# A change to a kernel

A Trainium2 kernel in raw Bass. Each change is traced through the code before it is run; then its result is given, and at the end why.

## The inputs

The reference program's inputs, by name, type and shape:

~~~text
x: float32 [8, 256, 128]
ctx_2048: float32 [8, 1601, 256]
mask_BxS2_if0: int32 [8, 1601]
mask_BxS2_ik0: int32 [8, 1601]
L0_attn_Wk: float32 [32, 128]
L0_attn_Wv: float32 [32, 128]
L0_attn_Wq: float32 [32, 128]
L0_attn_Wo: float32 [128, 32]
L0_attn_ckw: float32 [32, 4]
L0_attn_ckb: float32 [32]
L0_attn_cvw: float32 [32, 4]
L0_attn_cvb: float32 [32]
L0_attn_cqw: float32 [32, 4]
L0_attn_cqb: float32 [32]
L0_attn_mW1: float32 [32, 32]
L0_attn_mW2: float32 [32, 32]
L0_attn_aW: float32 [32, 128]
L0_attn_ab: float32 [32]
L0_attn_eW: float32 [32, 128]
L0_attn_eb: float32 [32]
L0_attn_tW: float32 [32, 128]
L0_attn_tb: float32 [32]
L0_attn_norm_g: float32 [128]
L0_attn_gW: float32 [128, 128]
L0_attn_gb: float32 [128]
L0_xattn_W_in: float32 [128, 128]
L0_xattn_b_in: float32 [128]
L0_xattn_g_res: float32 [128]
L0_xattn_g_init: float32 [256]
L0_ffn_Wr: float32 [128, 64]
L0_ffn_br: float32 [64]
L0_ffn_Wup: float32 [64, 128, 32]
L0_ffn_bup: float32 [64, 32]
L0_ffn_Wgate: float32 [64, 128, 32]
L0_ffn_bgate: float32 [64, 32]
L0_ffn_Wdown: float32 [64, 32, 128]
L0_ffn_bdown: float32 [64, 128]
L1_attn_W_qkv: float32 [128, 384]
L1_attn_b_qkv: float32 [384]
L1_attn_W_out: float32 [128, 128]
L1_attn_b_out: float32 [128]
L1_xattn_Wq: float32 [128, 1024]
L1_xattn_Wkv: float32 [256, 2048]
L1_xattn_null_kv: float32 [2, 64]
L1_xattn_Wout: float32 [1024, 128]
L1_xattn_ln_scale: float32 [128]
L1_xattn_ln_bias: float32 [128]
L1_ffn_router_w: float32 [128, 16]
L1_ffn_router_b: float32 [16]
L1_ffn_w_gate: float32 [16, 128, 176]
L1_ffn_w_up: float32 [16, 128, 176]
L1_ffn_w_down: float32 [16, 176, 128]
L1_ffn_sw_gate: float32 [128, 176]
L1_ffn_sw_up: float32 [128, 176]
L1_ffn_sw_down: float32 [176, 128]
L2_attn_wq0: float32 [128, 128]
L2_attn_wq1: float32 [128, 128]
L2_attn_wk0: float32 [128, 128]
L2_attn_wk1: float32 [128, 128]
L2_attn_wv: float32 [128, 128]
L2_attn_wo: float32 [128, 128]
L2_attn_l0: float32 [8]
L2_attn_l1: float32 [8]
L2_attn_l2: float32 [8]
L2_attn_l3: float32 [8]
L2_attn_ln_w: float32 [16, 8]
L2_attn_ln_b: float32 [16, 8]
L2_xattn_b: float32 [1]
L2_ffn_slot_init: float32 [64, 128]
L2_ffn_w1: float32 [256, 64]
L2_ffn_b1: float32 [64]
L2_ffn_w2: float32 [64, 64]
L2_ffn_b2: float32 [64]
L2_ffn_tau: float32 [1]
L2_ffn_Wih: float32 [384, 128]
L2_ffn_Whh: float32 [384, 128]
L2_ffn_bih: float32 [384]
L2_ffn_bhh: float32 [384]
L2_ffn_wq: float32 [128, 32]
L2_ffn_bq: float32 [32]
L2_ffn_wk: float32 [128, 32]
L2_ffn_bk: float32 [32]
L2_ffn_wv: float32 [128, 128]
L2_ffn_bv: float32 [128]
L2_ffn_ln_g: float32 [128]
L2_ffn_ln_b: float32 [128]
L2_ffn_wvp: float32 [128, 128]
L2_ffn_bvp: float32 [128]
L2_ffn_wo: float32 [128, 128]
L2_ffn_bo: float32 [128]
L3_attn_W_attn: float32 [128, 384]
L3_attn_b_attn: float32 [384]
L3_attn_W_proj: float32 [128, 128]
L3_attn_b_proj: float32 [128]
L3_xattn_w_qkv: float32 [384, 128]
L3_xattn_w_proj: float32 [128, 128]
L3_xattn_b_proj: float32 [128]
L3_ffn_w_gate: float32 [384, 128]
L3_ffn_w_up: float32 [384, 128]
L3_ffn_w_down: float32 [128, 384]
~~~

## The kernel

This version passes the check below. Parts that the changes do not touch are left out, as marked.

~~~python
from contextlib import ExitStack
import concourse.bass as bass
from concourse import mybir
F32 = mybir.dt.float32
BF16 = mybir.dt.bfloat16
I32 = mybir.dt.int32
ALU = mybir.AluOpType
ACT = mybir.ActivationFunctionType
AX = mybir.AxisListType
P = 128
B = 8
S = 256
D = 128
T = B * S
NT = T // P
BT = S // P
BANK = 512
SC = 1601
# ... lines 19 to 24 left out
        self.eng, self.sem, self.n = eng, sem, 0
# ... lines 26 to 29 left out
class Env:
    def __init__(self, nc, dram, ctx):
        self.nc, self.dram = nc, dram
        self.ctx_parts = None
        self.x_tok = ctx.enter_context(nc.sbuf_tensor("x_tok", [P, NT, D], F32))
        self.x_feat = ctx.enter_context(nc.sbuf_tensor("x_feat", [P, T], F32))
        self.branch = ctx.enter_context(nc.sbuf_tensor("branch", [P, NT, D], F32))
        self.ident = ctx.enter_context(nc.sbuf_tensor("ident", [P, P], F32))
        self.ps = ctx.enter_context(nc.psum_tensor("ps", [P, 8, BANK], F32))
# ... lines 39 to 61 left out
        self.tile, self.at = tile, {}
        col = 0
        for name, rows, cols in pieces:
# ... lines 65 to 73 left out
        self.env, self.nc, self.ctx, self.name = env, env.nc, ctx, name
        self.sems = []
        ctx.callback(self.clear)
    def sb(self, name, shape, dt=F32):
        self.ctx.callback(self.env.release, self.env.top)
        return self.env.take(shape, dt)
# ... lines 80 to 89 left out
    x_tok, x_feat, ident, ps = env.x_tok, env.x_feat, env.ident, env.ps
    with ExitStack() as ctx:
        st = Stage(env, ctx, "load")
        x_loaded, ident_loaded, turned = st.sem("x_loaded"), st.sem("ident_loaded"), st.sem("turned")
# ... lines 94 to 112 left out
    x_tok, x_feat, branch, ident, ps = env.x_tok, env.x_feat, env.branch, env.ident, env.ps
    with ExitStack() as ctx:
        st = Stage(env, ctx, name)
# ... lines 116 to 119 left out
        dve_own, moments_ready, std_ready = st.sem("dve_own"), st.sem("moments_ready"), st.sem("std_ready")
        normed, turned, stored = st.sem("normed"), st.sem("turned"), st.sem("stored")
# ... lines 122 to 163 left out
LAYOUT = {}
STAGE_FUNCS = {}
EXTRA = {}
HM = 32
CH = 64
NCH = S // CH
# ... lines 170 to 192 left out
    ps, x_feat = env.ps, env.x_feat
    W = m["W"]
    with ExitStack() as ctx:
        st = Stage(env, ctx, "mem_in")
# ... lines 197 to 205 left out
        dve_own, act_own = st.sem("dve_own"), st.sem("act_own")
# ... lines 207 to 302 left out
    ps = env.ps
    W = m["W"]
    last = c == NCH - 1
    cut = lambda name: m[name][:, :].rearrange("p (b c t) -> p b c t", c=NCH, t=CH)[:, :, c, :]
    kT, v2T, qT, qA, qB, A, Bc = (cut(n) for n in ("kT", "v2T", "qT", "qA", "qB", "A", "Bc"))
    M, R, E = cut("M"), cut("R"), cut("E")
    bank = lambda n, rows=HM, w=CH: ps[0:rows, n, :].rearrange("p (b t) -> p b t", t=w)
    with ExitStack() as ctx:
        st = Stage(env, ctx, f"chunk{c}")
        feat = lambda n: st.sb(n, [HM, B, CH])
        sig, h0, tmp, dsilu, dp, da, h, hA, hB = (feat(n) for n in
                                                  ("sig", "h0", "tmp", "dsilu", "dp", "da", "h", "hA", "hB"))
# ... lines 315 to 326 left out
        turned, norm2_ready, norm_ready, cg_ready = st.sem("turned"), st.sem("norm2_ready"), st.sem("norm_ready"), st.sem("cg_ready")
        y_ready, ysig_ready, h_ready, g2_ready = st.sem("y_ready"), st.sem("ysig_ready"), st.sem("h_ready"), st.sem("g2_ready")
        gm2_ready, out_ready, cgw_ready, upd_ready = st.sem("gm2_ready"), st.sem("out_ready"), st.sem("cgw_ready"), st.sem("upd_ready")
        dve_own = st.sem("dve_own")
        block = st.block()
        ident = env.ident
# ... lines 333 to 450 left out
    ps = env.ps
    W = m["W"]
    with ExitStack() as ctx:
        st = Stage(env, ctx, "mem_out")
# ... lines 455 to 458 left out
        dve_own = st.sem("dve_own")
# ... lines 460 to 494 left out
        st = Stage(env, ctx, "mem")
# ... lines 496 to 537 left out
    ps, x_feat, x_tok, branch = env.ps, env.x_feat, env.x_tok, env.branch
    with ExitStack() as ctx:
        st = Stage(env, ctx, "depool")
# ... lines 541 to 695 left out
    same = half[:, None] == half[None, :]
# ... lines 697 to 706 left out
    nc, ps, x_feat, ident = env.nc, env.ps, env.x_feat, env.ident
    W = e["W"]
    with ExitStack() as ctx:
        st = Stage(env, ctx, "rank")
# ... lines 711 to 875 left out
    ps, x_feat, ident, branch = env.ps, env.x_feat, env.ident, env.branch
    W = e["W"]
    with ExitStack() as ctx:
        st = Stage(env, ctx, "mlp0")
# ... lines 880 to 886 left out
        y_ready, y_copied, turned = st.sem("y_ready"), st.sem("y_copied"), st.sem("turned")
# ... lines 888 to 945 left out
        st = Stage(env, ctx, "exp0")
# ... lines 947 to 971 left out
    ps, x_feat, ident, branch = env.ps, env.x_feat, env.ident, env.branch
    with ExitStack() as ctx:
        st = Stage(env, ctx, "linatt")
# ... lines 975 to 1095 left out
    ps, x_feat, ident = env.ps, env.x_feat, env.ident
    with ExitStack() as ctx:
        st = Stage(env, ctx, "route")
        buf = lambda n: st.sb(n, [P, NT, E1])
        prob, rest, eq, seen, m1, both, weight = (buf(n) for n in
                                                  ("prob", "rest", "eq", "seen", "m1", "both", "weight"))
# ... lines 1102 to 1171 left out
    ps, x_feat, ident, branch = env.ps, env.x_feat, env.ident, env.branch
# ... lines 1173 to 1179 left out
        st = Stage(env, ctx, "mlp1")
# ... lines 1181 to 1186 left out
        y_copied, turned = st.sem("y_copied"), st.sem("turned")
# ... lines 1188 to 1253 left out
    out, at = [], 0
# ... lines 1255 to 1259 left out
class LongAttention:
    def __init__(self, st, nk, tiles, vd, q_of, k_of, v_of, out_of, unroll, head_col=None, stack=None, values=None):
        self.rows = stack or P
        self.values = values
        self.unroll = unroll
        self.env, self.nc, self.ps = st.env, st.nc, st.env.ps
        self.nk, self.tiles, self.vd = nk, tiles, vd
        self.q_of, self.k_of, self.v_of, self.head_col, self.out_of = q_of, k_of, v_of, head_col, out_of
        self.groups = [tiles[i:i + 4] for i in range(0, len(tiles), 4)]
# ... lines 1269 to 1276 left out
        self.oT = st.sb("oT", [vd, 2, P])
# ... lines 1278 to 1282 left out
        self.oT_ready, self.back_turned = st.sem("oT_ready"), st.sem("back_turned")
# ... lines 1284 to 1290 left out
        qt = k % 2
# ... lines 1292 to 1298 left out
        qt = k % 2
# ... lines 1300 to 1302 left out
        lo, hi = self.half(c)
        for c0 in range(lo, hi, BANK):
# ... lines 1305 to 1309 left out
        qt = k % 2
# ... lines 1311 to 1313 left out
        for i, (c, rows) in enumerate(self.groups[g]):
# ... lines 1315 to 1317 left out
    def pe_values(self, pe, u, k, g):
        pe.wait_ge(self.even_copied if g % 2 == 0 else self.odd_copied, 2 * u + g // 2 + 2)
        if g == 0:
            pe.wait_ge(self.oT_ready, u + 3)
            if self.values is not None and k % 2 == 0:
                pe.wait_ge(self.values.ready, u // 2 + 1)
        for i, (c, rows) in enumerate(self.groups[g]):
# ... lines 1325 to 1332 left out
    def pe_back(self, pe, k):
        pe.transpose(self.ps[:, 7, 0:self.vd], self.oT[:, k % 2, :], self.env.ident[0:self.vd, 0:self.vd]
                     ).then_inc(self.back_turned, 1)
    def pe_rest(self, pe, u, k, ahead, before=True):
# ... lines 1337 to 1353 left out
    def act_exp(self, act, u, k):
        qt = k % 2
        act.wait_ge(self.max_ready, u + 1)
        act.wait_ge(self.t_ready, 4 * u + 4)
        for c in range(2):
            lo, hi = self.half(c)
# ... lines 1360 to 1365 left out
        for i, (c, rows) in enumerate(self.groups[g]):
# ... lines 1367 to 1370 left out
        for a, b, rows in spans:
# ... lines 1372 to 1382 left out
    def dve_max(self, dve, u, k, c):
        qt = k % 2
        dve.wait_ge(self.s_ready, 2 * u + c + 5)
        lo, hi = self.half(c)
# ... lines 1387 to 1395 left out
        qt = k % 2
# ... lines 1397 to 1402 left out
    def dve_take(self, dve, u, k):
        dve.wait_ge(self.odd_used, 2 * u + 3)
        dve.tensor_copy(self.oT[:, k % 2, :], self.ps[0:self.vd, 6, 0:P]).then_inc(self.oT_ready, 1)
    def dve_out(self, dve, u, k):
        qt = k % 2
        dve.wait_ge(self.back_turned, u + 1)
# ... lines 1409 to 1416 left out
    def run_pool(self, pool, heads, new_head=None):
# ... lines 1418 to 1427 left out
    def run_pe(self, pe, heads, new_head=None):
# ... lines 1429 to 1442 left out
        self.pe_back_wait(pe, 2 * heads - 1)
        self.pe_back(pe, 1)
    def run_act(self, act, heads, new_head=None):
# ... lines 1446 to 1463 left out
    def run_dve(self, dve, heads, new_head=None):
# ... lines 1465 to 1492 left out
class HeadValues:
    def __init__(self, st, att_tiles, vd, v, heads, n_full, rest):
        self.v, self.vd, self.heads, self.n_full, self.rest = v, vd, heads, n_full, rest
        self.slots = [st.sb(f"vh{k}", [P, att_tiles, vd]) for k in range(2)]
# ... lines 1497 to 1499 left out
    def copy(self, pool, h, j, att):
        pool.wait_ge(att.oT_ready, 2 * h + 1)
        src = self.v[:, bass.ds(h // self.heads % 2, 1), :, bass.ds(h % self.heads * self.vd, self.vd)]
        src = src.rearrange("p o t d -> p (o t) d")
        slot = self.slots[j % 2]
        ins = None
        for t0, t1, rows in spans_of(self.n_full, self.rest, self.slots[0].shape[1]):
# ... lines 1507 to 1513 left out
PARTS = 3
TERMS = ((0, 0), (1, 0), (0, 1), (2, 0), (1, 1), (0, 2))
GROUP = 8
def split_to_dram(env, name, chunks, rows, cols, stores, source=None, load=None):
    with ExitStack() as ctx:
        st = Stage(env, ctx, name)
        held = st.sb("held", [rows, 2, cols]) if load else None
        rest = st.sb("rest", [rows, 2, cols])
# ... lines 1522 to 1529 left out
        def _(sp):
            def fetch(i):
                if load and i < chunks:
                    if i >= 2:
                        sp.wait_ge(rest_ready, i - 1)
                    sp.dma_start(held[:, i % 2, :], load(i)).then_inc(loaded[i % 2], 16)
# ... lines 1536 to 1541 left out
            for n in range(min(chunks, 2)):
                sp.wait_ge(stored[n], 48 * ((chunks - n + 1) // 2))
        @block.scalar
        def _(act):
            for i in range(chunks):
# ... lines 1547 to 1552 left out
                act.activation(part[:, i % 2, 1, :], rest[:, i % 2, :], ACT.Copy).then_inc(mid_ready, 1)
        @block.vector
        def _(dve):
            for i in range(chunks):
# ... lines 1557 to 1559 left out
                dve.tensor_tensor(rest[:, i % 2, :], x_of(i), part[:, i % 2, 0, :], ALU.subtract).then_inc(rest_ready, 1)
# ... lines 1561 to 1563 left out
def split_context(env):
    if env.ctx_parts is not None:
        return
    env.ctx_parts = env.nc.dram_tensor("ctx_parts", (PARTS, B, D, SC), BF16, kind="Internal").ap()
    split_to_dram(env, "split_ctx", B, D, SC, lambda i, n: env.ctx_parts[n, i, :, :],
                  load=lambda i: env.dram["ctx_feat"][i, 0:D, :])
def load_stack(sp, sem, dst, hd, side, source):
    for r, pair in enumerate(TERMS):
        sp.dma_start(dst[r * hd:(r + 1) * hd], source(pair[side]).rearrange("(h d) s -> d h s", d=hd)).then_inc(sem, 16)
def load_lane(sp, sem, dst, hd, side, source):
    for r, pair in enumerate(TERMS):
        sp.dma_start(dst[r * hd:(r + 1) * hd], source(pair[side])).then_inc(sem, 16)
class KeyMajorAttention:
    def __init__(self, st, heads, hd, rows, lanes, tiles, nk, out_of):
        self.env, self.nc, self.ps = st.env, st.nc, st.env.ps
        self.heads, self.hd, self.rows, self.lanes, self.tiles, self.nk, self.out_of = (heads, hd, rows, lanes, tiles,
                                                                                       nk, out_of)
# ... lines 1581 to 1599 stand in the diff
        self.max_rows = st.sb("max_rows", [32, P], BF16)
        self.rsum = st.sb("rsum", [P, 2, 4])
        names = ("ones_ready", "v_loaded", "v_ready", "stacks_loaded", "s_ready", "s_free", "split_ready", "turned_max",
                 "rows_ready", "max_loaded", "st_ready", "exp_done", "pv_done", "o_copied", "back_turned", "out_done",
                 "bank_clear", "dve_own", "pool_own")
        self.sem = {n: st.sem(n) for n in names}
# ... lines 1606 to 1619 stand in the diff
        link = Chain(pool, s["pool_own"])
        for base in range(0, P, P // self.lanes):
            link(pool.memset(self.kst[base + low:base + low + 32, :, :, :], 1.0))
            link(pool.memset(self.qst[base + low:base + low + 32, :, :, :], 1.0))
        pool.memset(self.vh[:, :, :, :, self.hd:self.hd + 1], 1.0).then_inc(s["ones_ready"], 1)
        pool.wait_ge(s["ones_ready"], 1)
        for b in range(B):
            pool.wait_ge(s["v_loaded"], (b + 1) * self.v_loads * 16)
            if b >= 2:
                pool.wait_ge(s["pv_done"], (b - 1) * self.per_batch * self.steps)
            for t0, t1, rows in spans:
# ... lines 1631 to 1673 stand in the diff
        s = self.sem
        g, t = u // self.steps, u % self.steps
        b, h0 = self.place(g)
        rows = self.tiles[t][1]
        pe.wait_ge(s["exp_done"], u + 1)
        if t == 0:
            if h0 == 0:
                pe.wait_ge(s["v_ready"], b + 1)
            if g == 0:
                pe.wait_ge(s["bank_clear"], 1)
            else:
                pe.wait_ge(s["o_copied"], g)
        for k in range(4):
            ins = pe.matmul(self.ps[32 * k:32 * k + self.hd + 1, 6, 0:S], self.vh[0:rows, b % 2, t, h0 + k, :],
# ... lines 1688 to 1716 stand in the diff
                self.pe_turn_max(pe, turns[u])
            if u in backs:
                self.pe_back(pe, backs[u])
        self.pe_values(pe, total - 1)
        self.pe_back(pe, self.groups - 1)
    def act_rows(self, act, g):
        s = self.sem
        act.wait_ge(s["turned_max"], g + 1)
        if g:
# ... lines 1726 to 1736 stand in the diff
        act.wait_ge(s["pv_done"], (g + 1) * self.steps)
        if g:
            act.wait_ge(s["back_turned"], g)
        act.activation(self.oT[:, :], self.ps[:, 6, 0:S], ACT.Copy).then_inc(s["o_copied"], 1)
    def run_act(self, act):
        s = self.sem
        total = self.groups * self.steps
        turns = {self.turn_step(g): g for g in range(1, self.groups)}
        self.act_rows(act, 0)
        for u in range(total):
            act.wait_ge(s["st_ready"], u + 1)
            if u >= 3:
                act.wait_ge(s["pv_done"], u - 2)
            rows = self.tiles[u % self.steps][1]
            act.activation(self.prob[0:rows, u % 3, :], self.ps[0:rows, 2 * (u % 2):2 * (u % 2) + 2, :].rearrange(
                "p n c -> p (n c)"), ACT.Exp).then_inc(s["exp_done"], 1)
            if u and u % self.steps == 0:
                self.act_take(act, u // self.steps - 1)
# ... lines 1755 to 1772 stand in the diff
        order = "p (e n x) -> p n e x" if self.lanes == 2 else "p (n e x) -> p n e x"
        part = self.parts[:, :].rearrange(order, n=PARTS, e=2)
        by_e = lambda t: t[:, :].rearrange("p (e x) -> p e x", e=2)
        link(dve.tensor_copy(part[:, 0, :, :], by_e(self.nmax)))
        link(dve.tensor_tensor(by_e(self.left), by_e(self.nmax), part[:, 0, :, :], ALU.subtract))
        link(dve.tensor_copy(part[:, 1, :, :], by_e(self.left)))
        dve.tensor_tensor(part[:, 2, :, :], by_e(self.left), part[:, 1, :, :], ALU.subtract
                          ).then_inc(s["split_ready"], 1)
        dve.wait_ge(s["split_ready"], g + 1)
    def dve_out(self, dve, link, g):
# ... lines 1783 to 1789 stand in the diff
                          ).then_inc(s["out_done"], 1)
    def run_dve(self, dve):
        s = self.sem
        link = Chain(dve, s["dve_own"])
        dve.tensor_copy(self.ident_h[:, :], self.env.ident[:, :])
# ... lines 1795 to 1810 stand in the diff
H2 = 8
HD2 = D // H2
MASKED = -1e30
WEIGHTS[7] = [("b", B, 1)]
def layout7(i, np):
    return {"b": np.broadcast_to(np.asarray(i["L2_xattn_b"]), (B, 1))}
# ... lines 1817 to 1820 left out
def stage7(env):
    nc, branch, x_feat = env.nc, env.branch, env.x_feat
    mask_parts = nc.dram_tensor("mask_parts", (PARTS, B, SC), BF16, kind="Internal").ap()
    q_parts = nc.dram_tensor("memory_q_parts", (PARTS, D, T), BF16, kind="Internal").ap()
    split_context(env)
    with ExitStack() as ctx:
        st = Stage(env, ctx, "memory_mask")
# ... lines 1828 to 1831 left out
        with ExitStack() as inner:
            sm = Stage(env, inner, "memory_term")
            loaded, own = sm.sem("loaded"), sm.sem("own")
# ... lines 1835 to 1840 left out
            def _(dve):
# ... lines 1842 to 1846 left out
                dve.tensor_scalar(scaled[:, :], x_feat[:, :], HD2 ** -0.5, None, ALU.mult)
        split_to_dram(env, "split_mask", 1, B, SC, lambda i, n: mask_parts[n], source=lambda i: mask[:, :])
        split_to_dram(env, "split_q2", 1, P, T, lambda i, n: q_parts[n], source=lambda i: scaled[:, :])
    tiles = key_tiles([SC])
    full = SC // P
    rest = SC - full * P
    with ExitStack() as inner:
        sa = Stage(env, inner, "memory_att")
        terms = len(TERMS) * HD2
        att = KeyMajorAttention(
            sa, H2, HD2, terms + PARTS, 1, tiles, SC,
            out_of=lambda b, h0: branch[:, b * BT:(b + 1) * BT, h0 * HD2:(h0 + 4) * HD2])
        s = att.sem
        att.loads, att.v_loads = 2 * len(TERMS) + 1, 2
# ... lines 1861 to 1885 stand in the diff
        @block.tensor
        def _(pe):
            att.run_pe(pe)
        @block.scalar
        def _(act):
            att.run_act(act)
# ... lines 1892 to 1896 left out
HP = 8
INNER = 2 * HP * HW
KN = SC + 1
PAIRW = 5 * P
WEIGHTS[4] = [("pairs", P, HP * PAIRW), ("half_scale", P, 2), ("null_k", P, 1), ("null_v", P, P),
              ("wout", P, HP * D), ("ln_scale", P, D), ("ln_bias", P, D)]
def layout4(i, np):
# ... lines 1904 to 1906 left out
    pairs = np.stack([a("Wq").reshape(P, HP, P), wk[0], wk[1], wv[0], wv[1]], 2).reshape(P, HP * PAIRW)
# ... lines 1908 to 1914 left out
def wide_output(env, W, o):
    ps, branch, ident = env.ps, env.branch, env.ident
    with ExitStack() as ctx:
        st = Stage(env, ctx, "wide_out")
        oT = [st.sb(f"oT{k}", [P, HP * P]) for k in range(2)]
        stats, moments = st.sb("stats", [P, NT, 6]), st.sb("moments", [P, NT, 2])
        std, rstd = st.sb("std", [P, NT]), st.sb("rstd", [P, NT])
        turned, copied, used = st.sem("turned"), st.sem("copied"), st.sem("used")
        moments_ready, std_ready, dve_own = st.sem("moments_ready"), st.sem("std_ready"), st.sem("dve_own")
# ... lines 1924 to 1926 left out
        def _(pe):
# ... lines 1928 to 1933 left out
            for t in range(NT):
# ... lines 1935 to 1939 left out
                ins.then_inc(turned, 1)
# ... lines 1941 to 1944 left out
        def _(act):
            for t in range(NT):
                act.wait_ge(turned, t + 1)
# ... lines 1948 to 1974 left out
def stage4(env):
    ps, branch, x_feat = env.ps, env.branch, env.x_feat
    with ExitStack() as ctx:
        st = Stage(env, ctx, "wide")
# ... lines 1979 to 1981 left out
        tiles = key_tiles([KN])
        full = SC // P
        rest = SC - full * P
        with ExitStack() as inner:
# ... lines 1986 to 2004 left out
            steps = [("q", 0)] + [("k", c) for c in range(4)] + [("v", c) for c in range(4)]
# ... lines 2006 to 2008 left out
            def _(sp):
# ... lines 2010 to 2013 left out
                for n in range(2):
                    sp.dma_start(v[rest:rest + 1, n, full, :], W("null_v")[0:1, :]).then_inc(null_moved, 16)
# ... lines 2016 to 2028 left out
                        pool.tensor_copy(wp[:, :], W("pairs")[:, bass.ds(g % HP * PAIRW, PAIRW)]
                                         ).then_inc(wp_ready, 1)
# ... lines 2031 to 2033 left out
            def _(pe):
                pe.wait_ge(null_moved, 32)
                def project(h, j):
# ... lines 2037 to 2042 left out
                    for n, (kind, c) in enumerate(steps):
                        if n >= 4:
                            pe.wait_ge(odd_out if n % 2 else even_out, (ODD if n % 2 else EVEN) * g + (n - 4) // 2 + 1)
                        bank = n % 4
# ... lines 2047 to 2049 left out
                        elif kind == "k":
                            hi = min(SC, (c + 1) * BANK)
# ... lines 2052 to 2067 left out
            def take(eng, g, j, parity, go):
                slot = j // 2 % 2
                ready, out, each = ((odd_ready, odd_out, ODD) if parity else (even_ready, even_out, EVEN))
                for n, (kind, c) in enumerate(steps):
# ... lines 2072 to 2074 left out
                    bank = n % 4
                    if kind == "q":
                        ins = go(q[:, slot, :], ps[:, bank, 0:S])
                    elif kind == "k":
                        hi = min(SC, (c + 1) * BANK)
# ... lines 2080 to 2102 left out
SL = 64
# ... lines 2104 to 2120 left out
def stage8(env):
    ps, x_feat, x_tok, ident, branch = env.ps, env.x_feat, env.x_tok, env.ident, env.branch
    with ExitStack() as ctx:
        st = Stage(env, ctx, "slots")
# ... lines 2125 to 2132 left out
        sums = st.sb("sums", [P, 2, NT])
# ... lines 2134 to 2142 left out
        att, attT = st.sb("att", [SL, B, SL]), st.sb("attT", [SL, B, SL])
# ... lines 2144 to 2164 left out
        def _(pe):
# ... lines 2166 to 2214 left out
            pe.wait_ge(s["v_ready"], 1)
# ... lines 2216 to 2272 left out
        def _(dve):
# ... lines 2274 to 2285 left out
            got = ps[:, 6, 0:3 * SL].rearrange("p (c k) -> p c k", c=3)
# ... lines 2287 to 2328 left out
            tt(v[:, :, :], ps[0:SL, 6:8, :].rearrange("p n (b d) -> p (n b) d", d=D),
               W("bv")[:, None, :].to_broadcast([SL, B, D]), ALU.add).then_inc(s["v_ready"], 1)
# ... lines 2331 to 2342 left out
            got = ps[0:SL, 4:6, :].rearrange("p n (b d) -> p (n b) d", d=D)
# ... lines 2344 to 2363 left out
HD3 = D // H3
KX = SC + S
# ... lines 2366 to 2372 left out
def project_qkv(env, name, W, w_tile, w_dram, q, k, v, bias=None, scale=1.0):
    ps, x_feat = env.ps, env.x_feat
    with ExitStack() as ctx:
        st = Stage(env, ctx, name)
        loaded, q_ready, k_ready, v_ready, q_read = (st.sem(n) for n in
# ... lines 2378 to 2384 left out
        def _(pe):
            pe.wait_ge(loaded, 16)
            for w, base, sem in (("wq", 0, q_ready), ("wk", 4, k_ready)):
# ... lines 2388 to 2394 left out
            ins.then_inc(v_ready, 1)
# ... lines 2396 to 2403 left out
        def _(dve):
# ... lines 2405 to 2409 left out
            dve.wait_ge(v_ready, 1)
            got = ps[:, 0:4, :].rearrange("p n (t d) -> p (n t) d", d=D)
# ... lines 2412 to 2415 left out
def project_out(env, name, w_out, bias):
    ps, branch, ident = env.ps, env.branch, env.ident
    with ExitStack() as ctx:
        st = Stage(env, ctx, name)
        turned, copied, out_ready = st.sem("turned"), st.sem("copied"), st.sem("out_ready")
# ... lines 2421 to 2423 left out
        def _(pe):
            for t in range(NT):
                ins = pe.transpose(ps[:, t // 4, (t % 4) * P:(t % 4 + 1) * P], branch[:, t, :], ident[:, :])
                if t % 4 == 3:
                    ins.then_inc(turned, 1)
# ... lines 2429 to 2435 left out
        def _(act):
            for g in range(4):
                act.wait_ge(turned, g + 1)
                act.activation(feat[:, g * BANK:(g + 1) * BANK], ps[:, g, :], ACT.Copy).then_inc(copied, 1)
        @block.vector
        def _(dve):
            dve.wait_ge(out_ready, 1)
            got = ps[:, 4:8, :].rearrange("p n (t d) -> p (n t) d", d=D)
# ... lines 2444 to 2447 left out
def stage10(env):
    nc, branch = env.nc, env.branch
    q_parts = nc.dram_tensor("crossself_q_parts", (PARTS, D, T), BF16, kind="Internal").ap()
    own_parts = nc.dram_tensor("crossself_k_parts", (PARTS, D, T), BF16, kind="Internal").ap()
    split_context(env)
    with ExitStack() as ctx:
        st = Stage(env, ctx, "crossself")
        wt = st.sb("w", [P, slab_cols(WEIGHTS[10])])
        W = Pack(wt, WEIGHTS[10])
        v_own = st.sb("v_own", [P, NT, D])
        with ExitStack() as inner:
            sq = Stage(env, inner, "crossself_keys")
            q, k_own = sq.sb("q", [P, T]), sq.sb("k_own", [P, T])
            project_qkv(env, "crossself_qkv", W, wt[:, :], env.dram["w10"], q[:, :], k_own[:, :], v_own[:, :, :],
                        scale=HD3 ** -0.5)
            both = (q, k_own)
            split_to_dram(env, "split_own", 2, P, T, lambda i, n: (q_parts, own_parts)[i][n],
                          source=lambda i: both[i][:, :])
        tiles = key_tiles([SC, S])
        own = len(tiles) - BT
        full = SC // P
        rest = SC - full * P
        with ExitStack() as inner:
            sa = Stage(env, inner, "crossself_att")
            att = KeyMajorAttention(
                sa, H3, HD3, len(TERMS) * HD3, 2, tiles, KX,
                out_of=lambda b, h0: branch[:, b * BT:(b + 1) * BT, h0 * HD3:(h0 + 4) * HD3])
            s = att.sem
            att.loads, att.v_loads = 6 * len(TERMS), 3
# ... lines 2477 to 2508 stand in the diff
            @block.tensor
            def _(pe):
                att.run_pe(pe)
            @block.scalar
            def _(act):
# ... lines 2514 to 2519 left out
HS = 16
HDS = D // HS
SPANS = ((0, P), (P, 3 * P))
BLOCKS = ((0, 0), (1, 0), (1, 1))
class ShortAttention:
    def __init__(self, st, sets, q_of, k_of, v, head_mask, add_terms, finish):
        self.env, self.ps, self.sets = st.env, st.env.ps, sets
# ... lines 2527 to 2530 left out
        self.heads = B * HS
# ... lines 2532 to 2538 left out
        self.pv_done, self.o_read, self.dve_own = st.sem("pv_done"), st.sem("o_read"), st.sem("dve_own")
    def place(self, u):
        return u // self.sets // HS, u // self.sets % HS
# ... lines 2542 to 2563 left out
        for qt, (lo, hi) in enumerate(SPANS):
# ... lines 2565 to 2576 left out
        st, j = k % self.sets, k // self.sets
# ... lines 2578 to 2580 left out
        for n, (qt, kt) in enumerate(BLOCKS):
# ... lines 2582 to 2662 left out
def load_short(env, st):
    both = st.sb("ident_causal", [P, 4 * P])
    half = st.sb("ident_causal_half", [P, 4 * P], BF16)
    with ExitStack() as ctx:
# ... lines 2667 to 2670 left out
        def _(sp):
            sp.dma_start(both[:, :], env.dram["short"]).then_inc(loaded, 16)
# ... lines 2673 to 2677 left out
def stage9(env):
    branch = env.branch
    with ExitStack() as ctx:
        st = Stage(env, ctx, "causal")
# ... lines 2682 to 2687 left out
        with ExitStack() as inner:
# ... lines 2689 to 2692 left out
            def finish(dve, h, j, o, rsum):
                dve.reciprocal(rinv[:, j, :], rsum[:, 0, :]).then_inc(att.dve_own, 1)
                dve.wait_ge(att.dve_own, h + 1)
                dst = branch[:, bass.ds(h // HS * BT, BT), bass.ds(h % HS * HDS, HDS)]
# ... lines 2697 to 2724 left out
def position_consts(i, np):
# ... lines 2726 to 2729 left out
    parts, rest = [], slopes.astype(np.float32)
    for _ in range(3):
        top = (rest.view(np.uint32) & np.uint32(0xFFFF0000)).view(np.float32)
        parts.append(top)
        rest = rest - top
# ... lines 2735 to 2738 left out
def stage6(env):
    ps, branch, x_feat = env.ps, env.branch, env.x_feat
    with ExitStack() as ctx:
        st = Stage(env, ctx, "diff")
# ... lines 2743 to 2749 left out
        with ExitStack() as inner:
# ... lines 2751 to 2754 left out
            q_read, k_read, dots_ready, exp_ready, own = (sp_.sem(n) for n in
# ... lines 2756 to 2763 left out
            def _(pe):
                pe.wait_ge(loaded, 16)
                for r in range(2):
                    for w, base, sem in (("wq", 0, q_read), ("wk", 4, k_read)):
# ... lines 2768 to 2801 left out
        with ExitStack() as inner:
# ... lines 2803 to 2811 left out
            def finish(dve, h, j, o, rsum):
                own = att.dve_own
                dve.reciprocal(rinv[:, j, :, :], rsum).then_inc(own, 1)
# ... lines 2815 to 2838 left out
            own, var_ready, std_ready = sn.sem("own"), sn.sem("var_ready"), sn.sem("std_ready")
# ... lines 2840 to 2864 left out
FT = FI // P
# ... lines 2866 to 2871 left out
    rows = lambda w: w.reshape(FT, P, D).transpose(1, 0, 2).reshape(P, FI)
# ... lines 2873 to 2875 left out
    nc, ps, x_feat, x_tok, ident, branch = env.nc, env.ps, env.x_feat, env.x_tok, env.ident, env.branch
# ... lines 2877 to 3014 left out
~~~

## The check

Each version is built for the chip and then run in the instruction-level simulator with its race detector on. The run must end, and the outputs must be finite and agree with the reference within bounds. A version can fail by a data race, a semaphore race, a deadlock, NaN or inf, wrong values, a read of memory that it has not written, or a refusal by the build. The simulator fills memory that was never written with NaN and refuses most reads of bytes that still belong to an earlier tile. The race detector takes semaphore waits and drains, with what follows from them, as order. Queue order serves between TensorE's matmuls and transposes, except in the row-tile case below; on another engine it does not order a compute instruction's write after an earlier compute instruction's read, whatever the distance. It also counts as data races, when nothing orders them, two engines on one PSUM bank and 32-partition quadrant, reads included; two matmuls from different row tiles of one tiling mode into one bank and quadrant; and two Pool instructions in which different Q7 cores both read or both write the same 16 partitions, the cores being counted from each operand's start partition. A wait on an engine's compute instruction covers its earlier compute instructions. Most reads of SBUF or PSUM bytes last written under another tensor's name are refused, padding included.

## Change 1, to the kernel above

~~~diff
--- before.py
+++ after.py
@@ -1581,19 +1581,20 @@
         self.steps = len(tiles)
         self.per_batch = heads // 4
         self.groups = B * self.per_batch
-        self.pairs = 16
-        self.lead = 8
+        self.looks = 24
+        self.lead = 12
         self.moves = lanes
-        cut = [nk * n // 4 for n in range(5)]
-        self.chunks = list(zip(cut[:-1], cut[1:]))
-        self.slots = heads // lanes
-        self.kst = st.sb("kst", [P, 2, self.slots, nk], BF16)
-        self.qst = st.sb("qst", [P, 2, self.slots, S], BF16)
+        self.units = self.groups // lanes
+        c = -(-2 * nk // 9)
+        self.both = [(i * c, (i + 1) * c) for i in range(3)]
+        self.alone, self.left_over = (3 * c, 4 * c), (4 * c, nk)
+        self.kst = st.sb("kst", [P, 4, 4, nk], BF16)
+        self.qst = st.sb("qst", [P, 4, 4, S], BF16)
         self.v = st.sb("v", [P, 2, self.steps, D])
         self.vh = st.sb("vh", [P, 2, self.steps, heads, hd + 1])
         self.prob = st.sb("prob", [P, 3, 4 * S])
         self.oT = st.sb("oT", [P, S])
-        self.part_max = st.sb("part_max", [P, 2, 8, 4])
+        self.part_max = st.sb("part_max", [P, 2, 8, 5])
         self.nmax = st.sb("nmax", [P, 8])
         self.left = st.sb("left", [P, 8])
         self.parts = st.sb("parts", [P, 24], BF16)
@@ -1606,14 +1607,16 @@
         self.ident_h = st.sb("ident_h", [P, P], BF16)
     def base(self, h):
         return 64 * (h % 2) if self.lanes == 2 else 0
-    def slot(self, h):
-        return h // self.lanes
+    def unit(self, g):
+        return g // self.lanes
+    def slot(self, g, k):
+        return (4 * g + k) // self.lanes % 4
     def place(self, g):
         return g // self.per_batch, g % self.per_batch * 4
-    def pairs_by(self, u):
-        return min(self.groups * self.pairs, self.pairs + self.lead + u * self.pairs // self.steps)
+    def looks_by(self, u):
+        return min(self.groups * self.looks, self.looks + self.lead + u * self.looks // self.steps)
     def turn_step(self, g):
-        return g * self.steps - self.lead + 3
+        return g * self.steps - self.lead * self.steps // self.looks + 3
     def run_pool(self, pool, spans):
         s = self.sem
         low = 32 if self.lanes == 2 else 96
@@ -1631,43 +1634,86 @@
                 ins = pool.tensor_copy(self.vh[0:rows, b % 2, t0:t1, :, 0:self.hd],
                                        self.v[0:rows, b % 2, t0:t1, :].rearrange("p t (h d) -> p t h d", d=self.hd))
             ins.then_inc(s["v_ready"], 1)
-    def pe_pair(self, pe, n):
+    def run_sp(self, sp, stacks, values):
         s = self.sem
-        g, k = n // self.pairs, n % self.pairs
-        b, h0 = self.place(g)
-        if k == 0 and h0 == 0:
-            pe.wait_ge(s["stacks_loaded"], (b + 1) * self.loads * 16)
-        if n:
-            pe.wait_ge(s["s_free"], n)
-        pair, qt, c = k // 8, k // 4 % 2, k % 4
-        lo, hi = self.chunks[c]
-        for e in range(2):
-            h = h0 + 2 * pair + e
+        sp.wait_ge(s["ones_ready"], 1)
+        for w in range(self.units):
+            if w:
+                sp.wait_ge(s["stacks_loaded"], w * self.loads * 16)
+            if w >= 4:
+                sp.wait_ge(s["st_ready"], (w - 3) * self.lanes * self.steps)
+            stacks(w)
+            if w % 2 == 0:
+                b = w // 2
+                if b:
+                    sp.wait_ge(s["v_loaded"], b * self.v_loads * 16)
+                if b >= 2:
+                    sp.wait_ge(s["v_ready"], b - 1)
+                values(b)
+    def pe_look(self, pe, n):
+        s = self.sem
+        g, i = n // self.looks, n % self.looks
+        ring = self.unit(g) % 4
+        if i == 0 and g % self.lanes == 0:
+            pe.wait_ge(s["stacks_loaded"], (self.unit(g) + 1) * self.loads * 16)
+        if n >= 2:
+            pe.wait_ge(s["s_free"], n - 1)
+        pair, qt, j = i // 12, i // 6 % 2, i % 6
+        def score(e, lo, hi, bank, c0):
+            h = 2 * pair + e
             r0, r1 = self.base(h), self.base(h) + self.rows
-            ins = pe.matmul(self.ps[:, 4 + e, 0:hi - lo], self.qst[r0:r1, b % 2, self.slot(h), qt * P:(qt + 1) * P],
-                            self.kst[r0:r1, b % 2, self.slot(h), lo:hi], start=True, stop=True)
+            return pe.matmul(self.ps[:, bank, c0:c0 + hi - lo],
+                             self.qst[r0:r1, ring, self.slot(g, h), qt * P:(qt + 1) * P],
+                             self.kst[r0:r1, ring, self.slot(g, h), lo:hi], start=True, stop=True)
+        if j % 2 == 0:
+            for e in range(2):
+                ins = score(e, *self.both[j // 2], 4 + e, 0)
+        else:
+            self.wait_misc(pe)
+            if j < 5:
+                ins = score(j // 2, *self.alone, 7, 0)
+            else:
+                for e in range(2):
+                    lo, hi = self.left_over
+                    ins = score(e, lo, hi, 7, e * S)
+            self.alone_done = n + 1
         ins.then_inc(s["s_ready"], 1)
+    def wait_misc(self, pe):
+        if self.turned:
+            pe.wait_ge(self.sem["rows_ready"], self.turned)
+        if self.backed:
+            pe.wait_ge(self.sem["out_done"], self.backed)
     def pe_turn_max(self, pe, g):
         s = self.sem
         pe.wait_ge(s["split_ready"], g + 1)
-        if g >= 2:
-            pe.wait_ge(s["out_done"], g - 1)
+        self.wait_misc(pe)
+        pe.wait_ge(s["s_free"], self.alone_done)
         pe.matmul(self.ps[0:24, 7, 0:P], self.parts[:, :], self.ident_h[:, :], start=True, stop=True
                   ).then_inc(s["turned_max"], 1)
+        self.turned = g + 1
+    def pe_back(self, pe, g):
+        s = self.sem
+        pe.wait_ge(s["o_copied"], g + 1)
+        self.wait_misc(pe)
+        pe.wait_ge(s["s_free"], self.alone_done)
+        for qt in range(2):
+            ins = pe.transpose(self.ps[:, 7, qt * P:P + qt * P], self.oT[:, qt * P:(qt + 1) * P],
+                               self.env.ident[:, :])
+        ins.then_inc(s["back_turned"], 1)
+        self.backed = g + 1
     def pe_scores(self, pe, u):
         s = self.sem
         g, t = u // self.steps, u % self.steps
-        b, h0 = self.place(g)
+        ring = self.unit(g) % 4
         c, rows = self.tiles[t]
         if t == 0:
             pe.wait_ge(s["max_loaded"], (g + 1) * self.moves * 16)
         if u >= 2:
             pe.wait_ge(s["exp_done"], u - 1)
         for k in range(4):
-            h = h0 + k
-            r0, r1 = self.base(h), self.base(h) + self.rows + PARTS
+            r0, r1 = self.base(k), self.base(k) + self.rows + PARTS
             ins = pe.matmul(self.ps[0:rows, 2 * (u % 2) + k % 2, k // 2 * S:(k // 2 + 1) * S],
-                            self.kst[r0:r1, b % 2, self.slot(h), c:c + rows], self.qst[r0:r1, b % 2, self.slot(h), :],
+                            self.kst[r0:r1, ring, self.slot(g, k), c:c + rows], self.qst[r0:r1, ring, self.slot(g, k), :],
                             start=True, stop=True)
         ins.then_inc(s["st_ready"], 1)
     def pe_values(self, pe, u):
@@ -1688,29 +1734,20 @@
                             self.prob[0:rows, u % 3, k % 2 * 2 * S + k // 2 * S:k % 2 * 2 * S + k // 2 * S + S],
                             start=(t == 0), stop=(t == self.steps - 1))
         ins.then_inc(s["pv_done"], 1)
-    def pe_back(self, pe, g):
-        s = self.sem
-        pe.wait_ge(s["o_copied"], g + 1)
-        pe.wait_ge(s["rows_ready"], min(self.groups, g + 2))
-        if g:
-            pe.wait_ge(s["out_done"], g)
-        for qt in range(2):
-            ins = pe.transpose(self.ps[:, 7, P + qt * P:2 * P + qt * P], self.oT[:, qt * P:(qt + 1) * P],
-                               self.env.ident[:, :])
-        ins.then_inc(s["back_turned"], 1)
     def run_pe(self, pe):
         total = self.groups * self.steps
         turns = {self.turn_step(g): g for g in range(1, self.groups)}
         backs = {(g + 1) * self.steps + 2: g for g in range(self.groups - 1)}
-        for n in range(self.pairs):
-            self.pe_pair(pe, n)
+        self.turned = self.backed = 0
+        for n in range(self.looks):
+            self.pe_look(pe, n)
         self.pe_turn_max(pe, 0)
-        for n in range(self.pairs, self.pairs_by(0)):
-            self.pe_pair(pe, n)
+        for n in range(self.looks, self.looks_by(0)):
+            self.pe_look(pe, n)
         for u in range(total):
             self.pe_scores(pe, u)
-            for n in range(self.pairs_by(u), self.pairs_by(u + 1)):
-                self.pe_pair(pe, n)
+            for n in range(self.looks_by(u), self.looks_by(u + 1)):
+                self.pe_look(pe, n)
             if u:
                 self.pe_values(pe, u - 1)
             if u in turns:
@@ -1726,11 +1763,10 @@
             act.wait_ge(s["max_loaded"], g * self.moves * 16)
         act.activation(self.max_rows[0:24, :], self.ps[0:24, 7, 0:P], ACT.Copy).then_inc(s["rows_ready"], 1)
         act.wait_ge(s["rows_ready"], g + 1)
-        b, h0 = self.place(g)
-        per = 24 // self.lanes
+        per, n = 24 // self.lanes, 4 // self.lanes
         for e in range(self.lanes):
             r0 = self.base(e) + self.rows
-            act.dma_start(self.qst[r0:r0 + PARTS, b % 2, self.slot(h0):self.slot(h0) + 4 // self.lanes, :],
+            act.dma_start(self.qst[r0:r0 + PARTS, self.unit(g) % 4, self.slot(g, 0):self.slot(g, 0) + n, :],
                           self.max_rows[e * per:(e + 1) * per, :]).then_inc(s["max_loaded"], 16)
     def act_take(self, act, g):
         s = self.sem
@@ -1755,18 +1791,27 @@
             if u in turns:
                 self.act_rows(act, turns[u])
         self.act_take(act, self.groups - 1)
-    def dve_pair(self, dve, n):
+    def dve_look(self, dve, n):
         s = self.sem
-        g, k = n // self.pairs, n % self.pairs
-        pair, qt, c = k // 8, k // 4 % 2, k % 4
-        lo, hi = self.chunks[c]
+        g, i = n // self.looks, n % self.looks
+        pair, qt, j = i // 12, i // 6 % 2, i % 6
         order = "p (e s q) c -> p e s q c" if self.lanes == 2 else "p (s e q) c -> p e s q c"
-        dst = self.part_max[:, g % 2, :, :].rearrange(order, e=2, s=2, q=2)[:, :, pair, qt, c]
+        dst = self.part_max[:, g % 2, :, :].rearrange(order, e=2, s=2, q=2)[:, :, pair, qt, :]
         dve.wait_ge(s["s_ready"], n + 1)
-        dve.tensor_reduce(dst, self.ps[:, 4:6, 0:hi - lo], AX.X, ALU.max).then_inc(s["s_free"], 1)
+        if j % 2 == 0:
+            lo, hi = self.both[j // 2]
+            ins = dve.tensor_reduce(dst[:, :, j // 2], self.ps[:, 4:6, 0:hi - lo], AX.X, ALU.max)
+        elif j < 5:
+            lo, hi = self.alone
+            ins = dve.tensor_reduce(dst[:, j // 2, 3:4], self.ps[:, 7, 0:hi - lo], AX.X, ALU.max)
+        else:
+            lo, hi = self.left_over
+            ins = dve.tensor_reduce(dst[:, :, 4], self.ps[:, 7, :].rearrange("p (e c) -> p e c", e=2)[:, :, 0:hi - lo],
+                                    AX.X, ALU.max)
+        ins.then_inc(s["s_free"], 1)
     def dve_split(self, dve, link, g):
         s = self.sem
-        dve.wait_ge(s["s_free"], (g + 1) * self.pairs)
+        dve.wait_ge(s["s_free"], (g + 1) * self.looks)
         link(dve.tensor_reduce(self.nmax[:, :], self.part_max[:, g % 2, :, :], AX.X, ALU.max, negate=True))
         if g:
             dve.wait_ge(s["turned_max"], g)
@@ -1783,7 +1828,7 @@
         s = self.sem
         b, h0 = self.place(g)
         dve.wait_ge(s["back_turned"], g + 1)
-        got = self.ps[:, 7, P:3 * P].rearrange("p (q h d) -> p q h d", q=2, h=4)
+        got = self.ps[:, 7, 0:2 * P].rearrange("p (q h d) -> p q h d", q=2, h=4)
         link(dve.reciprocal(self.rsum[:, :, :], got[:, :, :, self.hd]))
         dve.tensor_tensor(self.out_of(b, h0).rearrange("p q (h d) -> p q h d", d=self.hd), got[:, :, :, 0:self.hd],
                           self.rsum[:, :, :, None].to_broadcast([P, 2, 4, self.hd]), ALU.mult
@@ -1795,16 +1840,16 @@
         dve.memset(self.ps[:, 6, :], 0.0).then_inc(s["bank_clear"], 1)
         dve.wait_ge(s["bank_clear"], 1)
         total = self.groups * self.steps
-        backs = {(g + 1) * self.steps + 3: g for g in range(self.groups - 1)}
-        for n in range(self.pairs_by(0)):
-            self.dve_pair(dve, n)
-            if n % self.pairs == self.pairs - 1:
-                self.dve_split(dve, link, n // self.pairs)
+        backs = {(g + 1) * self.steps + 2: g for g in range(self.groups - 1)}
+        def look(n):
+            self.dve_look(dve, n)
+            if n % self.looks == self.looks - 1:
+                self.dve_split(dve, link, n // self.looks)
+        for n in range(self.looks_by(0)):
+            look(n)
         for u in range(total):
-            for n in range(self.pairs_by(u), self.pairs_by(u + 1)):
-                self.dve_pair(dve, n)
-                if n % self.pairs == self.pairs - 1:
-                    self.dve_split(dve, link, n // self.pairs)
+            for n in range(self.looks_by(u), self.looks_by(u + 1)):
+                look(n)
             if u in backs:
                 self.dve_out(dve, link, backs[u])
         self.dve_out(dve, link, self.groups - 1)
@@ -1861,25 +1906,21 @@
         block = sa.block()
         @block.sync
         def _(sp):
-            def fetch(b):
-                if b:
-                    sp.wait_ge(s["stacks_loaded"], b * att.loads * 16)
-                    sp.wait_ge(s["v_loaded"], b * att.v_loads * 16)
-                if b >= 2:
-                    sp.wait_ge(s["st_ready"], (b - 1) * att.per_batch * att.steps)
-                    sp.wait_ge(s["v_ready"], b - 1)
-                n = b % 2
-                load_stack(sp, s["stacks_loaded"], att.qst[:, n, :, :], HD2, 0, lambda k: q_parts[k, :, b * S:(b + 1) * S])
-                load_stack(sp, s["stacks_loaded"], att.kst[:, n, :, :], HD2, 1, lambda k: env.ctx_parts[k, b])
-                sp.dma_start(att.kst[terms:terms + PARTS, n, :, :],
-                             mask_parts[:, b, None, :].to_broadcast([PARTS, H2, SC])).then_inc(s["stacks_loaded"], 16)
+            def stacks(w):
+                b, h0 = w // 2, w % 2 * 4 * HD2
+                rows = slice(h0, h0 + 4 * HD2)
+                load_stack(sp, s["stacks_loaded"], att.kst[:, w % 4, :, :], HD2, 1,
+                           lambda k: env.ctx_parts[k, b, rows, :])
+                load_stack(sp, s["stacks_loaded"], att.qst[:, w % 4, :, :], HD2, 0,
+                           lambda k: q_parts[k, rows, b * S:(b + 1) * S])
+                sp.dma_start(att.kst[terms:terms + PARTS, w % 4, :, :],
+                             mask_parts[:, b, None, :].to_broadcast([PARTS, 4, SC])).then_inc(s["stacks_loaded"], 16)
+            def values(b):
                 src = env.dram["ctx"][b, :, D:CD]
-                sp.dma_start(att.v[:, n, 0:full, :], src[0:full * P, :].rearrange("(t p) d -> p t d", p=P)
+                sp.dma_start(att.v[:, b % 2, 0:full, :], src[0:full * P, :].rearrange("(t p) d -> p t d", p=P)
                              ).then_inc(s["v_loaded"], 16)
-                sp.dma_start(att.v[0:rest, n, full, :], src[full * P:SC, :]).then_inc(s["v_loaded"], 16)
-            sp.wait_ge(s["ones_ready"], 1)
-            for b in range(B):
-                fetch(b)
+                sp.dma_start(att.v[0:rest, b % 2, full, :], src[full * P:SC, :]).then_inc(s["v_loaded"], 16)
+            att.run_sp(sp, stacks, values)
         @block.gpsimd
         def _(pool):
             att.run_pool(pool, spans_of(full, rest, len(tiles)))
@@ -2477,32 +2518,25 @@
             block = sa.block()
             @block.sync
             def _(sp):
-                def fetch(b):
-                    if b:
-                        sp.wait_ge(s["stacks_loaded"], b * att.loads * 16)
-                        sp.wait_ge(s["v_loaded"], b * att.v_loads * 16)
-                    if b >= 2:
-                        sp.wait_ge(s["st_ready"], (b - 1) * att.per_batch * att.steps)
-                        sp.wait_ge(s["v_ready"], b - 1)
-                    n = b % 2
+                def stacks(w):
+                    b, r = w // 2, w % 4
                     tokens = slice(b * S, (b + 1) * S)
                     for e in range(2):
                         rows = slice(64 * e, 64 * (e + 1))
-                        side = lambda t: t.rearrange("(s e d) t -> e s d t", e=2, d=HD3)[e].rearrange("s d t -> d s t")
-                        load_lane(sp, s["stacks_loaded"], att.qst[rows, n, :, :], HD3, 0,
+                        side = lambda t: t.rearrange("(w s e d) t -> w e d s t", w=2, e=2, d=HD3)[w % 2, e]
+                        load_lane(sp, s["stacks_loaded"], att.kst[rows, r, :, 0:SC], HD3, 1,
+                                  lambda k: side(env.ctx_parts[k, b]))
+                        load_lane(sp, s["stacks_loaded"], att.qst[rows, r, :, :], HD3, 0,
                                   lambda k: side(q_parts[k, :, tokens]))
-                        load_lane(sp, s["stacks_loaded"], att.kst[rows, n, :, 0:SC], HD3, 1,
-                                  lambda k: side(env.ctx_parts[k, b]))
-                        load_lane(sp, s["stacks_loaded"], att.kst[rows, n, :, SC:KX], HD3, 1,
+                        load_lane(sp, s["stacks_loaded"], att.kst[rows, r, :, SC:KX], HD3, 1,
                                   lambda k: side(own_parts[k, :, tokens]))
+                def values(b):
                     src = env.dram["ctx"][b, :, D:CD]
-                    sp.dma_start(att.v[:, n, 0:full, :], src[0:full * P, :].rearrange("(t p) d -> p t d", p=P)
+                    sp.dma_start(att.v[:, b % 2, 0:full, :], src[0:full * P, :].rearrange("(t p) d -> p t d", p=P)
                                  ).then_inc(s["v_loaded"], 16)
-                    sp.dma_start(att.v[0:rest, n, full, :], src[full * P:SC, :]).then_inc(s["v_loaded"], 16)
-                    sp.dma_start(att.v[:, n, own:, :], v_own[:, b * BT:(b + 1) * BT, :]).then_inc(s["v_loaded"], 16)
-                sp.wait_ge(s["ones_ready"], 1)
-                for b in range(B):
-                    fetch(b)
+                    sp.dma_start(att.v[0:rest, b % 2, full, :], src[full * P:SC, :]).then_inc(s["v_loaded"], 16)
+                    sp.dma_start(att.v[:, b % 2, own:, :], v_own[:, b * BT:(b + 1) * BT, :]).then_inc(s["v_loaded"], 16)
+                att.run_sp(sp, stacks, values)
             @block.gpsimd
             def _(pool):
                 att.run_pool(pool, spans_of(full, rest, len(tiles)))
~~~

### Trace

1. Hunks in order.
- `__init__`: `pairs` 16 becomes `looks` 24. There are new key ranges `both`, `alone` and `left_over`. `kst`/`qst` become four rings of four slots, and `part_max` gets 5 columns.
- Helpers: `unit`, `slot(g,k)`, `looks_by`, `turn_step`.
- `run_sp` loads per unit. `pe_look` uses banks 4, 5 and 7.
- `wait_misc`, `pe_turn_max` and `pe_back` guard bank 7. `pe_back` moves to columns 0:256.
- `pe_scores` and `act_rows` get ring indices.
- `dve_look`, `dve_split` and `dve_out` follow, and the DVE `backs` moves from +3 to +2.
- stage7 and stage10 get `stacks(w)` and `values(b)`.

2. Shapes. Stage7 has 8 heads, hd 16, lanes 1, 13 steps, 16 groups, 16 units. In stage10 `kst` has four slots and `side` splits 128 as (w=2, s, e=2, d). With s=4, HD3=8 and H3=16. That gives lanes 2, 15 steps, 32 groups, 16 units and 48 term rows. `kst` was 2·8·nk and is now 4·4·nk per partition, which is equal. `part_max` grows by 64 bytes. Growth is small, so no sum is needed.

3. Do the key ranges fit? For nk=1601, c=ceil(3202/9)=356. `both` ends at 1068, `alone` is 1068–1424, `left_over` is 1424–1601, width 177. For nk=1857, c=413. The ends are 1239 and 1652, and the last width is 205. All are below 512, and the halves of bank 7 hold 256. `part_max` columns 0–2 come from even j, column 3 from j=1 (e=0) and j=3 (e=1), and column 4 from j=5. Every one of the five is written before the split reduces them.

4. Slots. Lanes 1: (4g+k)%4=k, and unit g. Lanes 2: g even gives 0,0,1,1 and g odd gives 2,2,3,3, with unit g//2. The DMA in `act_rows` starts at slot 0 or 2 and covers n=2, or 4 for lanes 1. The head order agrees with w%2 in `side` and with `w % 2 * 4 * HD2`.

5. Load counts. Stage7 does 6+6+1=13 DMAs against loads 13. Stage10 does 2·18=36 against 36. SP waits for `w * loads * 16` before unit w, so the count is exact. For w≥4 it waits for `st_ready >= (w-3)*lanes*steps`; at w=4 in stage7 that is 13, all scores of unit 0. The looks on that ring come earlier in the PE stream, so they are covered too. `v` at b=2 waits for `v_ready` 1, which is the copy out of slot 0. The loads overwrite memset rows only after `ones_ready`. These reuses are ordered.

6. Can PE and DVE lock up? Stage7: looks_by(0)=36 and turn_step(g)=13g-6+3=13g-3. The looks of group g finish when 36+(u+1)·24//13 ≥ 24g+24, so at u=13g-7, before the turn. After the turn, the next odd look waits for `rows_ready` g+1. ScalarE reaches `act_rows` after exp u, whose scores are already issued. At u=13(g+1)+2 PE does `pe_back` after looks(u), and DVE does `dve_out` after looks(u). The next odd look waits for `out_done`, which DVE gives before its looks(u+1). `o_copied` comes from `act_take` at u=13(g+1). The first trip (turn 0, then looks 24–35 behind `rows_ready` 1) has `act_rows(0)` as ScalarE's first work. At the end, the last `pe_back` waits for `s_free` of the last bank 7 look, which DVE has done. Stage10: 12·15//24=7, the turn is at 15g-4 and the looks are done at 15g-8. No cycle appears.

7. Bank reuse between looks. Look n≥2 waits for `s_free >= n-1`, so look n-2 has been reduced. Even looks use banks 4 and 5, odd looks use bank 7, and parity repeats because 24 is even. Look 3 (bank 7, e=1) waits for 2, covering look 1. Look 5 waits for 4, covering look 3. For turns and backs, `s_free >= alone_done` covers the last DVE read of bank 7. `wait_misc` covers ScalarE's row copy and DVE's output read. DVE waits for `s_ready` n+1 before each read. Engine-against-engine collisions in bank 7 are closed by these lines.

8. What about two matmuls inside one look? Even looks write `4 + e`, separate banks. For j=5:
`for e in range(2): lo, hi = self.left_over; ins = score(e, lo, hi, 7, e * S)`.
Both go to bank 7, columns 0:w and 256:256+w, all four quadrants. `start=True` on the second clears bits only, and nothing accumulates, so the values survive that.
Does each take its operands from the same row tile? `r0 = self.base(h)` with `h = 2*pair + e`. Stage7 has base 0 for both, with 96 rows. These are one row tile, so queue order serves.
Stage10 has lanes 2: e=0 gives rows 0:48 and e=1 gives rows 64:112, because `base` returns `64 * (h % 2)`. Forty-eight rows at 0 and at 64 are two row tiles of the 64-row mode.

9. Is there a wait between them? `score` contains none. `wait_misc` and `s_free` are placed before the first of the pair, and the only increment is after the second. The Trainium skill's PSUM page says two TensorE writes from different row tiles of one tiling mode into one bank and quadrant raise the collision error; disjoint columns do not separate them. The tensor engine page adds that different row groups run concurrently, starting about 4 ns apart. First occurrence: stage10, look n=5, columns 0:205 and 256:461 of bank 7.

10. Could another line have kept the lanes apart? In `pe_scores` the bank is `2 * (u % 2) + k % 2`, so the lanes lie in different banks. The `alone` looks put e=0 and e=1 in bank 7 too, but in looks 1 and 3, with the `s_free` wait between. Only j=5 pairs them unguarded, and it recurs at n=11, 17, 23 and so on.

11. Remaining places. `dve_out` reads columns 0:256, matching `pe_back`. The `left_over` reduce reads [P,2,w] into [P,2]; the `alone` reduce reads [P,w] into [P,1]. Each has one PSUM input and an fp32 output in SBUF. The `qst` rows written by `act_rows` for a reused ring follow `turned_max`, which comes after the older scores in PE order. No earlier fault is found in stage7.

12. Weighing. Waits, loads, rings and ranges hold. The fault is certain on every schedule: in stage10, the two `left_over` matmuls from row tiles 0 and 64 share bank 7 with nothing ordering them. The forecast is a data race, reported as a PSUM bank conflict between row tiles. The residual doubt is whether left-out lines give H3 and the bases a different form.

Verdict before the run: it fails with a data race (chance of passing: 6 in 100).

### Result

The version failed with a data race.

~~~text
PsumBankConflict: PSUM bank conflict (core 0): PE WRITE(ps) and the earlier PE WRITE(ps) both use PSUM bank 7, partitions 0-31, and nothing orders them: the earlier instruction is PE instruction #19250 and engine PE is only synchronized with PE instructions through #19247. PSUM collision: two Tensor Engine matmuls from different row tiles (stationary operands at SBUF partitions 0 and 64, tiling mode 64x128) write the same PSUM bank quadrant (partitions 0-127 and 0-127) without ordering. The PE array runs different row tiles of one tiling mode concurrently; on trn2 this is NRT error 1004 (PSUM_COLLISION) at 4 or more fp32 columns per matmul and silently wrong sums at 1-2 columns.
Prior Instruction I-18046 :  PE Matmult wait:S[crossself_att_s_free]>=4 out=[dt.float32@ps_set+3584:[[4096, 128], [1, 205]]] in=[dt.bfloat16@arena_set+7028:[[83968, 48], [1, 205]], dt.bfloat16@arena_set+35088:[[83968, 48], [1, 128]]] start_tensor_calc=True stop_tensor_calc=True tile_size=(64, 128) tile_position=(0, 0) 
Current Instruction I-18047 :  PE Matmult out=[dt.float32@ps_set+3840:[[4096, 128], [1, 205]]] in=[dt.bfloat16@arena_set+5380980:[[83968, 48], [1, 205]], dt.bfloat16@arena_set+5409040:[[83968, 48], [1, 128]]] start_tensor_calc=True stop_tensor_calc=True tile_size=(64, 128) tile_position=(64, 0)  update:S[crossself_att_s_ready]++1
~~~

## Trying a fix

Steps 8 and 9 found it: I-18046 and I-18047 are the `left_over` pair of look 5, both in bank 7, from row tiles 0 and 64. A completion wait between them supplies the missing order and keeps the look's layout; steps 7 and 10 clear the other pairs.

~~~diff
--- before.py
+++ after.py
@@ -1603,5 +1603,5 @@
         names = ("ones_ready", "v_loaded", "v_ready", "stacks_loaded", "s_ready", "s_free", "split_ready", "turned_max",
                  "rows_ready", "max_loaded", "st_ready", "exp_done", "pv_done", "o_copied", "back_turned", "out_done",
-                 "bank_clear", "dve_own", "pool_own")
+                 "bank_clear", "dve_own", "pool_own", "pe_own")
         self.sem = {n: st.sem(n) for n in names}
         self.ident_h = st.sb("ident_h", [P, P], BF16)
@@ -1677,4 +1677,7 @@
                     lo, hi = self.left_over
                     ins = score(e, lo, hi, 7, e * S)
+                    if e == 0:
+                        ins.then_inc(s["pe_own"], 1)
+                        pe.wait_ge(s["pe_own"], n // 6 + 1)
             self.alone_done = n + 1
         ins.then_inc(s["s_ready"], 1)
~~~

The first matmul of each pair raises `pe_own` and the second waits for it. Looks with j = 5 are n = 5, 11, 17 and so on, so `n // 6 + 1` counts them exactly, up to 128 in stage10. The wait depends only on an issued matmul, so it adds no deadlock. One more semaphore is a small risk; a later fault in stage10 that the stop hid is the larger one. Chance of passing: 88 in 100.

The patched version passed the check.

The run confirms the cure: the second `left_over` matmul now waits for the first to complete. The patched version was not run on a chip. The wait is unconditional, so memory_att, with both operands in one row tile, gets order that it does not need; a test of `self.lanes` would confine it. The two matmuls of each such look no longer overlap. The bank layout and all other parts of the change remain.

## Why change 1 failed

The rule is the check's: TensorE queue order does not serve across row tiles of one mode, so two such writes to one bank and quadrant need order from a semaphore wait or a drain. Before the change `pe_pair` gave each lane its own bank with `4 + e`, so no order was needed. By the PSUM page such a collision on a chip ends the run with error 1004 at 4 or more columns.

The trace in hindsight. The forecast was right, and steps 8 and 9 decided it.

Two details are false. Step 8 says stage7 has "base 0 for both, with 96 rows"; the constructor gets `terms + PARTS`, so the operands of its looks have 99 rows. Step 6 says "looks 24–35 behind `rows_ready` 1"; look 24 is even and skips `wait_misc`, so the first such wait is at look 25. Neither touches the verdict.

The line that defines H3 is left out, but the printed `side` split and the four slots give the HD3 = 8 of step 2, and the message's 48 rows over six terms confirm it. The patched version, whose repair touches only this pair, passed, which supports what the trace closed on waits, rings and loads.

To carry over. When a change packs matmuls that used separate PSUM banks into one bank, compare the start partitions of their stationary operands for every caller. If they fall in different row tiles of one tiling mode and share a quadrant of the bank, a semaphore wait or a drain must order them, directly or through another engine, even for disjoint columns.
